# A change to a kernel

A Trainium2 kernel in raw Bass. Each change is traced through the code before it is run; then its result is given, and at the end why.

## The inputs

From the reference program:

~~~python
kernel_name = 'mk_dlrm_tower_d1_rec_r8_3a6445'
~~~

The reference program's inputs, by name, type and shape:

~~~text
dense_ctx: float32 [512, 16]
ids: int32 [512, 39]
tbl_0: float32 [1250, 16]
tbl_1: float32 [1250, 16]
tbl_2: float32 [12500, 16]
tbl_3: float32 [1250, 16]
tbl_4: float32 [125000, 16]
tbl_5: float32 [1250, 16]
tbl_6: float32 [1250, 16]
tbl_7: float32 [12500, 16]
tbl_8: float32 [125000, 16]
tbl_9: float32 [1250, 16]
tbl_10: float32 [125000, 16]
tbl_11: float32 [1000, 16]
tbl_12: float32 [1000, 16]
tbl_13: float32 [125000, 16]
tbl_14: float32 [1000, 16]
tbl_15: float32 [125000, 16]
tbl_16: float32 [1250, 16]
tbl_17: float32 [1250, 16]
tbl_18: float32 [1250, 16]
tbl_19: float32 [125000, 16]
tbl_20: float32 [1250, 16]
tbl_21: float32 [1250, 16]
tbl_22: float32 [12500, 16]
tbl_23: float32 [12500, 16]
tbl_24: float32 [12500, 16]
tbl_25: float32 [12500, 16]
tbl_26: float32 [125000, 16]
tbl_27: float32 [125000, 16]
tbl_28: float32 [1000, 16]
tbl_29: float32 [1000, 16]
tbl_30: float32 [1250, 16]
tbl_31: float32 [125000, 16]
tbl_32: float32 [125000, 16]
tbl_33: float32 [12500, 16]
tbl_34: float32 [1250, 16]
tbl_35: float32 [125000, 16]
tbl_36: float32 [1000, 16]
tbl_37: float32 [12500, 16]
tbl_38: float32 [1250, 16]
W_top1: float32 [272, 512]
b_top1: float32 [512]
W_top2: float32 [512, 256]
b_top2: float32 [256]
W_top3: float32 [256, 1]
L0_rec_W1: float32 [128, 39, 39]
L0_rec_b1: float32 [128]
L0_rec_W2: float32 [128, 128, 39]
L0_rec_b2: float32 [128]
~~~

## The kernel

This version passes the check below. Lines that stand in the diff are not repeated here, as marked.

~~~python
import concourse.bass as bass
from concourse import mybir
from contextlib import ExitStack
TABLES = 39
def build_tower(nc, dense_t, ids, tables, w1_fwd, w1_rev, b1, w2_t, b2, w_top1, b_top1, w_top2,
                b_top2, w_top3, y_out):
    F32, F32R, I32 = mybir.dt.float32, mybir.dt.float32r, mybir.dt.int32
    ALU = mybir.AluOpType
    ACT = mybir.ActivationFunctionType
    AX = mybir.AxisListType.X
    P = 128
    BATCH, FIELDS = ids.shape
    D = tables[0].shape[1]
    S = b1.shape[0]
    BLOCKS = BATCH // P
    TILES = 4
    STEPS_PER_BLOCK = D // TILES
# ... lines 18 to 42 stand in the diff
    DENSE = dense_t.shape[0]
    ctx = ExitStack()
    with ctx:
        def sb(name, shape, dt=F32):
            return ctx.enter_context(nc.sbuf_tensor(name, shape, dt))
        def pb(name, shape):
            return ctx.enter_context(nc.psum_tensor(name, shape, F32))
        def sem(name):
            return ctx.enter_context(nc.semaphore(name))
        ids_sb = sb("ids_sb", [P, BLOCKS * FIELDS], I32)
# ... lines 53 to 60 stand in the diff
        w1r = sb("w1r", [KR, KT, S])
        w1s = sb("w1s", [KR, KT, S])
        w2 = sb("w2", [S, FIELDS * S])
        w2_hi = sb("w2_hi", [S, FIELDS * S], F32R)
        w2_lo = sb("w2_lo", [S, FIELDS * S], F32R)
        b1c = sb("b1c", [S, 1])
        b2r = sb("b2r", [P, S])
# ... lines 68 to 77 stand in the diff
        p1_t = sb("p1_t", [S, BATCH])
        p2_n = sb("p2_n", [P, BLOCKS, S])
        p2_t = sb("p2_t", [S, BATCH])
        dense = sb("dense", [DENSE, BATCH])
        wt1 = sb("wt1", [P, 2, HID1])
        wt1_dense = sb("wt1_dense", [DENSE, HID1])
        wt2 = sb("wt2", [P, C1, HID2])
        wt3 = sb("wt3", [P, C2])
        bt1 = sb("bt1", [P, C1])
        bt2 = sb("bt2", [P, C2])
        hid1 = sb("hid1", [P, C1, BATCH])
        hid2 = sb("hid2", [P, C2, BATCH])
# ... lines 90 to 96 stand in the diff
        w2_in = sem("w2_in")
        bias_in = sem("bias_in")
        mlp_in = sem("mlp_in")
        ones_set = sem("ones_set")
        ident_set = sem("ident_set")
        ids_staged = sem("ids_staged")
        rows_in = sem("rows_in")
        x0_ready = sem("x0_ready")
# ... lines 105 to 113 stand in the diff
        lo_done = sem("lo_done")
        p1_done = sem("p1_done")
        ya_full = sem("ya_full")
        yv_full = sem("yv_full")
        prod_done = sem("prod_done")
        added = sem("added")
        macs = sem("macs")
# ... lines 121 to 126 stand in the diff
        p2t_set = sem("p2t_set")
        h1_full = sem("h1_full")
        h1_set = sem("h1_set")
        h2_full = sem("h2_full")
        h2_set = sem("h2_set")
        y_full = sem("y_full")
        y_set = sem("y_set")
        y_stored = sem("y_stored")
        def x0_scalar(i, q, m):
            return x0[:, bass.ds(i * STEP_X0 + (m * TILES + q), 1)]
        def w2_cols(w, g, n):
            return w[:, GM * g * S:(GM * g + n) * S]
        block = ctx.enter_context(nc.Block())
        @block.sync
# ... lines 141 to 147 stand in the diff
                             src[0:full, :].rearrange("(t p) s -> p t s", p=KR)).then_inc(w1_in, 16)
# ... lines 149 to 154 stand in the diff
            sp.dma_start(wt2[:], w_top2.rearrange("(k p) n -> p k n", p=P)).then_inc(mlp_in, 16)
# ... lines 156 to 161 stand in the diff
        @block.gpsimd
        def _(pool):
            def stage_ids(blk):
                nc.gpsimd.tensor_copy(ids_blk[:], ids_sb[:, bass.ds(blk * FIELDS, FIELDS)]).then_inc(ids_staged, 1)
                pool.wait_ge(ids_staged, blk + 1)
            def gather(fields):
                for f in fields:
                    nc.gpsimd.indirect_dma_start(
                        out=rows[:, f * D:(f + 1) * D], out_offset=None, in_=tables[f],
# ... lines 171 to 198 stand in the diff
                    pool.wait_ge(x0_ready, (blk + 1) * STEPS_PER_BLOCK)
                    stage_ids(blk + 1)
                for k in range(STEPS_PER_BLOCK):
                    for q in range(TILES):
                        add_tile(blk * STEPS_PER_BLOCK + k, q)
                        if gathers and k < GATHER_STEPS:
                            f = (k * TILES + q) * per_tile
                            gather(range(min(f, FIELDS), min(f + per_tile, FIELDS)))
                    if gathers and k == GATHER_STEPS - 1:
                        spread_x0(blk + 1)
            pool.wait_ge(ids_in, 16)
            stage_ids(0)
            gather(range(FIELDS))
            nc.gpsimd.memset(ones[:], 1.0).then_inc(ones_set, 1)
            pool.wait_ge(ones_set, 1)
            nc.gpsimd.affine_select(out=ident[:], in_=ones[:], compare_op=ALU.is_equal, fill=0.0, base=0,
                                    pattern=[[-1, P]], channel_multiplier=1).then_inc(ident_set, 1)
            spread_x0(0)
            block_of_steps(0, True)
# ... lines 218 to 264 stand in the diff
                out = bank[:, 0:n * S]
                hi, lo = x1_hi[:, q * P:(q + 1) * P], x1_lo[:, q * P:(q + 1) * P]
                nc.tensor.matmul(out, hi, w2_cols(w2_hi, g, n), start=True, stop=False)
                nc.tensor.matmul(out, hi, w2_cols(w2_lo, g, n), start=False, stop=False)
                nc.tensor.matmul(out, lo, w2_cols(w2_hi, g, n), start=False, stop=True).then_inc(full, 1)
            def step(i, last):
                for q in range(TILES):
                    if q == 0:
                        pe.wait_ge(lo_done, i * 2 + 1)
                    if q == TILES - 1:
# ... lines 275 to 290 stand in the diff
            with nc.tensor.Fori(1, STEPS - 1) as i:
                step(i, False)
            step(STEPS - 1, True)
# ... lines 294 to 327 stand in the diff
                    act.wait_ge(lo_done, i * 2)
                    act.wait_ge(p1_done, i)
                nc.scalar.activation(x1[:], x1_ps[:], ACT.Relu, bias=b1c[:, 0:1]).then_inc(x1_done, 1)
            def split_hi(i, part):
# ... lines 332 to 373 stand in the diff
            step(0, False)
            with nc.scalar.Fori(1, STEPS - 1) as i:
# ... lines 376 to 405 stand in the diff
                nc.vector.tensor_tensor(x1_lo[:, cols], x1[:, cols], x1_hi[:, cols], ALU.subtract).then_inc(lo_done, 1)
            def sum_x1(i):
                dve.wait_ge(x1_done, i + 1)
                nc.vector.tensor_reduce(p1[:, bass.ds(i * P, P)], x1[:].rearrange("s (q b) -> s b q", b=P),
                                        AX, ALU.add).then_inc(p1_done, 1)
            def mac_group(i, q, k):
                g, n = V_GROUPS[k]
                tile = i * TILES + q
# ... lines 414 to 420 stand in the diff
                    if op == 0:
                        nc.vector.scalar_tensor_tensor(out=half, in0=y, scalar=x, in1=b2r[:], op0=ALU.mult,
                                                       op1=ALU.add).then_inc(macs, 1)
                    elif op == 1:
                        nc.vector.tensor_scalar(half, y, x, None, ALU.mult).then_inc(macs, 1)
                    else:
                        dve.wait_ge(macs, tile * V_OPS + (op - 1))
                        nc.vector.scalar_tensor_tensor(out=half, in0=y, scalar=x, in1=half, op0=ALU.mult,
# ... lines 429 to 451 stand in the diff
                    else:
                        dve.wait_ge(p2_done, tile)
                        nc.vector.scalar_tensor_tensor(out=out, in0=total[:], scalar=0.0, in1=out, op0=ALU.max,
# ... lines 455 to 472 stand in the diff
            dve.wait_ge(w1_in, 16 * 4)
            nc.vector.tensor_tensor(w1s[:, 0:KT - 1, :], w1f[:, 0:KT - 1, :], w1r[:, 0:KT - 1, :],
                                    ALU.add).then_inc(w1_fold, 1)
            dve.wait_ge(w1_fold, 1)
            nc.vector.tensor_copy(w1s[0:FIELDS, 0, :], w1f[0:FIELDS, 0, :])
            nc.vector.tensor_tensor(w1s[0:k_rows[-1], KT - 1, :], w1f[0:k_rows[-1], KT - 1, :],
                                    w1r[0:k_rows[-1], KT - 1, :], ALU.add).then_inc(w1_fold, 1)
# ... lines 480 to 494 stand in the diff
                                    p1[:].rearrange("s (k j b) -> s k b j", k=BLOCKS, b=P),
                                    AX, ALU.add).then_inc(p_sums, 1)
            dve.wait_ge(p2_done, STEPS * TILES)
            nc.vector.tensor_reduce(p2_n[:], p2[:].rearrange("p (k j s) -> p k s j", k=BLOCKS, s=S),
                                    AX, ALU.add).then_inc(p_sums, 1)
def kernel(**inputs):
    import numpy as np
    import concourse.bacc as bacc
    from concourse import mybir as mb
    from concourse.bass_utils import run_bass_kernel_spmd
    fields = TABLES
    shifts = (fields + 1) // 2
    m = np.tile(np.arange(fields), shifts)
    far = (m + np.repeat(np.arange(shifts), fields)) % fields
    w1 = np.asarray(inputs["L0_rec_W1"])
    def columns(a):
        return np.asarray(a).reshape(-1, 128).T
    arrays = {
        "dense_t": np.asarray(inputs["dense_ctx"]).T,
        "ids": inputs["ids"],
        **{f"tbl_{f}": inputs[f"tbl_{f}"] for f in range(fields)},
        "w1_fwd": w1[:, m, far].T,
        "w1_rev": w1[:, far, m].T,
        "b1": inputs["L0_rec_b1"],
        "w2_t": np.asarray(inputs["L0_rec_W2"]).transpose(1, 2, 0).reshape(128, -1),
        "b2": inputs["L0_rec_b2"],
        "w_top1": inputs["W_top1"], "b_top1": columns(inputs["b_top1"]),
        "w_top2": inputs["W_top2"], "b_top2": columns(inputs["b_top2"]),
        "w_top3": columns(inputs["W_top3"]),
    }
    arrays = {k: np.ascontiguousarray(a) for k, a in arrays.items()}
    batch = arrays["ids"].shape[0]
    nc = bacc.Bacc("TRN2", target_bir_lowering=False, num_devices=1)
    aps = {k: nc.dram_tensor(k, a.shape, mb.dt.from_np(a.dtype), kind="ExternalInput").ap() for k, a in arrays.items()}
    tables = [aps.pop(f"tbl_{f}") for f in range(fields)]
    y_out = nc.dram_tensor("y_out", (batch, 1), mb.dt.float32, kind="ExternalOutput").ap()
    build_tower(nc, tables=tables, y_out=y_out, **aps)
    result = run_bass_kernel_spmd(nc, [arrays], core_ids=[0])
    return result.results[0]["y_out"]
~~~

## The check

Each version is built for the chip and then run in the instruction-level simulator with its race detector on. The run must end, and the outputs must be finite and agree with the reference within bounds. A version can fail by a data race, a semaphore race, a deadlock, NaN or inf, wrong values, a read of memory that it has not written, or a refusal by the build. The simulator fills memory that was never written with NaN and refuses most reads of bytes that still belong to an earlier tile.

## Change 1, to the kernel above

~~~diff
--- before.py
+++ after.py
@@ -18,25 +18,34 @@
     STEPS = BLOCKS * STEPS_PER_BLOCK
     SHIFTS = (FIELDS + 1) // 2
     PAIRS = FIELDS * SHIFTS
-    KT = -(-PAIRS // P)
-    KR = 112
+    KS = P // FIELDS
+    KR = KS * FIELDS
+    KT = -(-SHIFTS // KS)
     k_rows = [min(KR, PAIRS - KR * t) for t in range(KT)]
     WIDE = FIELDS + SHIFTS - 1
-    STEP_X0 = WIDE * TILES
-    FD = FIELDS * TILES
+    STEP_X0 = FIELDS * TILES
     NS = TILES * P
+    PAIR = 2
     GM = 4
-    groups = [(g, min(GM, FIELDS - GM * g)) for g in range(-(-FIELDS // GM))]
-    NG = len(groups)
-    V_GROUPS, A_GROUPS = groups[0::2], groups[1::2]
+    KINDS = "AVAVAAVAAV"
+    NG = len(KINDS)
+    groups = [(g, min(GM, FIELDS - GM * g)) for g in range(NG)]
+    V_GROUPS = [x for x in groups if KINDS[x[0]] == "V"]
+    A_GROUPS = [x for x in groups if KINDS[x[0]] == "A"]
     NV, NA = len(V_GROUPS), len(A_GROUPS)
     V_OPS = sum(n for _, n in V_GROUPS)
-    ADDS = NA - 1
-    V_RING, A_RING = 2, 4
-    PROD_RING = 4
-    assert (TILES * NV) % V_RING == 0 and (TILES * NA) % A_RING == 0 and (TILES * NA) % PROD_RING == 0
-    Z_CHUNKS = 5
-    ZS = SHIFTS // Z_CHUNKS
+    ADDS = NA - 2
+    V_RING, A_RING = 4, 3
+    assert (TILES * NV) % V_RING == 0 and (TILES * NA) % A_RING == 0
+    assert KINDS[-1] == "V" and GM * NG >= FIELDS and all(n == GM for _, n in A_GROUPS)
+    T_AT = 1
+    X0T_AT = 3
+    PAIRS_AT = [17 + 2 * t for t in range(KT)]
+    L1_AT = [19 + 2 * t for t in range(KT)]
+    RELU_AT = L1_AT[-1] + 2
+    LO_AT = RELU_AT + 2
+    P1_AT = 11
+    FINISH_AT = [1, 3, 4, 6, 8]
     GATHER_STEPS = 3
     HID1, HID2 = w_top1.shape[1], w_top2.shape[1]
     C1, C2 = HID1 // P, HID2 // P
@@ -53,8 +62,12 @@
         ids_blk = sb("ids_blk", [P, FIELDS], I32)
         rows = sb("rows", [P, FIELDS * D])
         x0 = sb("x0", [P, STEPS * STEP_X0])
-        pairs = sb("pairs", [P, PAIRS * TILES])
-        pairs_t = sb("pairs_t", [KR, KT, NS])
+        x0_step = sb("x0_step", [P, STEP_X0])
+        x0_t = sb("x0_t", [PAIR * FIELDS, TILES // PAIR, P])
+        scratch = nc.dram_tensor("x0_scratch", (WIDE, NS), F32, kind="Internal").ap()
+        near = sb("near", [KR, NS])
+        far = sb("far", [KR, KT, NS])
+        pairs = sb("pairs", [KR, KT, NS])
         ident = sb("ident", [P, P])
         ones = sb("ones", [P, P])
         w1f = sb("w1f", [KR, KT, S])
@@ -68,10 +81,10 @@
         x1 = sb("x1", [S, NS])
         x1_hi = sb("x1_hi", [S, NS], F32R)
         x1_lo = sb("x1_lo", [S, NS], F32R)
-        prod = sb("prod", [P, PROD_RING, GM * S])
+        prod = sb("prod", [P, NA, GM * S])
         psum_g = sb("psum_g", [P, 2, GM * S])
         acc = sb("acc", [P, 2, 2 * S])
-        fold = sb("fold", [P, 2 * S])
+        fold = sb("fold", [P, GM * S])
         total = sb("total", [P, S])
         p1 = sb("p1", [S, STEPS * P])
         p2 = sb("p2", [P, STEPS * S])
@@ -90,7 +103,6 @@
         y_sb = sb("y_sb", [1, BATCH])
         yv = [pb(f"yv{i}", [P, GM * S]) for i in range(V_RING)]
         ya = [pb(f"ya{i}", [P, GM * S]) for i in range(A_RING)]
-        pt = pb("pt", [P, NS])
         x1_ps = pb("x1_ps", [P, NS])
         ids_in = sem("ids_in")
         w1_in = sem("w1_in")
@@ -105,9 +117,12 @@
         w1_fold = sem("w1_fold")
         w2_hi_set = sem("w2_hi_set")
         w2_lo_set = sem("w2_lo_set")
+        x0_staged = sem("x0_staged")
+        x0t_full = sem("x0t_full")
+        x0t_set = sem("x0t_set")
+        scratch_in = sem("scratch_in")
+        factors_in = sem("factors_in")
         pairs_done = sem("pairs_done")
-        pt_full = sem("pt_full")
-        pt_read = sem("pt_read")
         l1_done = sem("l1_done")
         x1_done = sem("x1_done")
         hi_done = sem("hi_done")
@@ -121,6 +136,7 @@
         fold_a = sem("fold_a")
         fold_b = sem("fold_b")
         fold_c = sem("fold_c")
+        fold_d = sem("fold_d")
         p2_done = sem("p2_done")
         p_sums = sem("p_sums")
         p2t_full = sem("p2t_full")
@@ -141,7 +157,6 @@
         def _(sp):
             sp.dma_start(ids_sb[:].rearrange("p (k f) -> p k f", f=FIELDS),
                          ids.rearrange("(k p) f -> p k f", p=P)).then_inc(ids_in, 16)
-            sp.dma_start(w2[:], w2_t).then_inc(w2_in, 16)
             full = KR * (KT - 1)
             for dst, src in ((w1f, w1_fwd), (w1r, w1_rev)):
                 sp.dma_start(dst[:, 0:KT - 1, :],
@@ -149,6 +164,7 @@
                 sp.dma_start(dst[0:k_rows[-1], KT - 1, :], src[full:PAIRS, :]).then_inc(w1_in, 16)
             sp.dma_start(b1c[:], b1.rearrange("(s a) -> s a", a=1)).then_inc(bias_in, 16)
             sp.dma_start(b2r[:], b2.partition_broadcast(P)).then_inc(bias_in, 16)
+            sp.dma_start(w2[:], w2_t).then_inc(w2_in, 16)
             sp.dma_start(dense[:], dense_t).then_inc(mlp_in, 16)
             sp.dma_start(wt1[:], w_top1[0:2 * P, :].rearrange("(k p) n -> p k n", p=P)).then_inc(mlp_in, 16)
             sp.dma_start(wt1_dense[:], w_top1[2 * P:2 * P + DENSE, :]).then_inc(mlp_in, 16)
@@ -156,6 +172,23 @@
             sp.dma_start(wt3[:], w_top3).then_inc(mlp_in, 16)
             sp.dma_start(bt1[:], b_top1).then_inc(mlp_in, 16)
             sp.dma_start(bt2[:], b_top2).then_inc(mlp_in, 16)
+            def spread_factors(i):
+                sp.wait_ge(x0t_set, i + 1)
+                for r in range(PAIR):
+                    to = scratch.rearrange("f (j r b) -> f j r b", r=PAIR, b=P)[:, :, r, :]
+                    of = x0_t[r * FIELDS:(r + 1) * FIELDS]
+                    sp.dma_start(to[0:FIELDS], of).then_inc(scratch_in, 16)
+                    sp.dma_start(to[FIELDS:WIDE], of[0:WIDE - FIELDS]).then_inc(scratch_in, 16)
+                sp.wait_ge(scratch_in, (i + 1) * (32 * PAIR))
+                for j in range(KS):
+                    part = slice(j * FIELDS, (j + 1) * FIELDS)
+                    n = len(range(j, SHIFTS, KS))
+                    src = bass.AP(scratch.tensor, j * NS, [[NS, FIELDS], [KS * NS, n], [1, NS]])
+                    sp.dma_start(near[part, :], scratch[0:FIELDS, :]).then_inc(factors_in, 16)
+                    sp.dma_start(far[part, 0:n, :], src).then_inc(factors_in, 16)
+            spread_factors(0)
+            with nc.sync.Fori(1, STEPS) as i:
+                spread_factors(i)
             sp.wait_ge(y_set, 1)
             sp.dma_start(y_out.rearrange("b a -> a b"), y_sb[:]).then_inc(y_stored, 16)
             sp.wait_ge(y_stored, 16)
@@ -171,28 +204,24 @@
                         in_offset=bass.IndirectOffsetOnAxis(ap=ids_blk[:, f:f + 1], axis=0)).then_inc(rows_in, 16)
             def spread_x0(blk):
                 pool.wait_ge(rows_in, (blk + 1) * (16 * FIELDS))
-                src = rows[:].rearrange("p (f k t) -> p k f t", k=STEPS_PER_BLOCK, t=TILES)
                 n = STEPS_PER_BLOCK * STEP_X0
-                dst = x0[:, bass.ds(blk * n, n)].rearrange("p (k f t) -> p k f t", k=STEPS_PER_BLOCK, t=TILES)
-                for k in range(STEPS_PER_BLOCK):
-                    nc.gpsimd.tensor_copy(dst[:, k, 0:FIELDS], src[:, k])
-                    last = nc.gpsimd.tensor_copy(dst[:, k, FIELDS:WIDE], src[:, k, 0:WIDE - FIELDS])
-                last.then_inc(x0_ready, STEPS_PER_BLOCK)
+                nc.gpsimd.tensor_copy(
+                    x0[:, bass.ds(blk * n, n)].rearrange("p (k f t) -> p k f t", k=STEPS_PER_BLOCK, t=TILES),
+                    rows[:].rearrange("p (f k t) -> p k f t", k=STEPS_PER_BLOCK, t=TILES)
+                ).then_inc(x0_ready, STEPS_PER_BLOCK)
             def add_tile(i, q):
                 tile = i * TILES + q
+                out = psum_g[:, q % 2, :]
                 for j in range(ADDS):
-                    n = A_GROUPS[j + 1][1] * S
-                    slot = (q * NA + j + 1) % PROD_RING
-                    out = psum_g[:, q % 2, 0:n]
                     pool.wait_ge(prod_done, tile * NA + (j + 2))
                     if j == 0:
                         if not (isinstance(i, int) and i == 0 and q < 2):
                             pool.wait_ge(fold_a, tile - 1)
-                        before = prod[:, (q * NA) % PROD_RING, 0:n]
+                        before = prod[:, 0, :]
                     else:
                         pool.wait_ge(added, tile * ADDS + j)
                         before = out
-                    nc.gpsimd.tensor_tensor(out, before, prod[:, slot, 0:n], ALU.add).then_inc(added, 1)
+                    nc.gpsimd.tensor_tensor(out, before, prod[:, j + 1, :], ALU.add).then_inc(added, 1)
             def block_of_steps(blk, gathers):
                 per_tile = -(-FIELDS // (GATHER_STEPS * TILES))
                 if gathers:
@@ -218,47 +247,37 @@
             with nc.gpsimd.Fori(1, BLOCKS - 1) as blk:
                 block_of_steps(blk, True)
             block_of_steps(BLOCKS - 1, False)
-        def pt_at(t):
-            return 2 * t + 1
-        def l1_at(t):
-            return 2 * t + 4
-        def next_step_work(q, g):
-            pos = (q - 1) * NG + g
-            if q in (1, 2):
-                return [("pt", t) for t in range(KT) if pt_at(t) == pos] + \
-                       [("l1", t) for t in range(KT) if l1_at(t) == pos]
-            return []
         @block.tensor
         def _(pe):
-            def transpose_pairs(i, t):
-                pe.wait_ge(pairs_done, (i + 1) * Z_CHUNKS)
-                if not (isinstance(i, int) and i == 0 and t == 0):
-                    pe.wait_ge(pt_read, i * KT + t)
+            def transpose_x0(i):
+                pe.wait_ge(x0_staged, i + 1)
+                if not (isinstance(i, int) and i == 0):
+                    pe.wait_ge(x1_done, i)
+                n = PAIR * FIELDS
+                for j in range(TILES // PAIR):
+                    last = nc.tensor.transpose(x1_ps[0:n, j * P:(j + 1) * P], x0_step[:, j * n:(j + 1) * n], ident[:])
+                last.then_inc(x0t_full, 1)
+            def layer1(i, t):
+                pe.wait_ge(pairs_done, i * KT + (t + 1))
+                if t == 0:
+                    pe.wait_ge(x0t_set, i + 1)
                 n = k_rows[t]
-                src = pairs[:].rearrange("p (k t) -> p t k", t=TILES)
-                for q in range(TILES):
-                    last = nc.tensor.transpose(pt[0:n, q * P:(q + 1) * P], src[:, q, KR * t:KR * t + n], ident[:])
-                last.then_inc(pt_full, 1)
-            def layer1(i, t):
-                pe.wait_ge(pt_read, i * KT + (t + 1))
-                if t == 0 and not (isinstance(i, int) and i == 0):
-                    pe.wait_ge(x1_done, i)
-                n = k_rows[t]
-                last = nc.tensor.matmul(x1_ps[:], w1s[0:n, t, :], pairs_t[0:n, t, :],
+                last = nc.tensor.matmul(x1_ps[:], w1s[0:n, t, :], pairs[0:n, t, :],
                                         start=(t == 0), stop=(t == KT - 1))
                 if t == KT - 1:
                     last.then_inc(l1_done, 1)
             def layer2(i, q, g, n):
                 tile = i * TILES + q
-                k = g // 2
                 static = isinstance(i, int)
-                if g % 2 == 0:
+                if KINDS[g] == "V":
+                    k = V_GROUPS.index((g, n))
                     if not (static and tile * NV + k < V_RING):
                         back = k - V_RING
                         done = sum(m for _, m in V_GROUPS[:back % NV + 1]) + (back // NV) * V_OPS
                         pe.wait_ge(macs, tile * V_OPS + done)
                     bank, full = yv[(q * NV + k) % V_RING], yv_full
                 else:
+                    k = A_GROUPS.index((g, n))
                     if not (static and tile * NA + k < A_RING):
                         pe.wait_ge(prod_done, tile * NA + (k - A_RING + 1))
                     bank, full = ya[(q * NA + k) % A_RING], ya_full
@@ -275,16 +294,16 @@
                         pe.wait_ge(lo_done, i * 2 + 2)
                     for g, n in groups:
                         layer2(i, q, g, n)
-                        for kind, t in ([] if last else next_step_work(q, g)):
-                            (transpose_pairs if kind == "pt" else layer1)(i + 1, t)
+                        at = q * NG + g
+                        if not last and at == T_AT:
+                            transpose_x0(i + 1)
+                        if not last and at in L1_AT:
+                            layer1(i + 1, L1_AT.index(at))
             pe.wait_ge(ident_set, 1)
+            transpose_x0(0)
+            pe.wait_ge(w1_fold, 2)
             for t in range(KT):
-                transpose_pairs(0, t)
-                if t == 0:
-                    pe.wait_ge(w1_fold, 2)
-                if t > 0:
-                    layer1(0, t - 1)
-            layer1(0, KT - 1)
+                layer1(0, t)
             pe.wait_ge(w2_hi_set, 1)
             pe.wait_ge(w2_lo_set, 1)
             step(0, False)
@@ -294,34 +313,41 @@
             pe.wait_ge(mlp_in, 16 * 7)
             pe.wait_ge(p_sums, 2)
             for k in range(BLOCKS):
-                last = nc.tensor.transpose(pt[:, k * P:(k + 1) * P], p2_n[:, k, :], ident[:])
+                last = nc.tensor.transpose(x1_ps[:, k * P:(k + 1) * P], p2_n[:, k, :], ident[:])
             last.then_inc(p2t_full, 1)
             for c in range(C1):
                 cols = slice(c * P, (c + 1) * P)
-                nc.tensor.matmul(ya[c][:], wt1[:, 0, cols], p1_t[:], start=True, stop=False)
-                nc.tensor.matmul(ya[c][:], wt1_dense[:, cols], dense[:], start=False, stop=False)
+                nc.tensor.matmul(yv[c][:], wt1[:, 0, cols], p1_t[:], start=True, stop=False)
+                nc.tensor.matmul(yv[c][:], wt1_dense[:, cols], dense[:], start=False, stop=False)
                 pe.wait_ge(p2t_set, 1)
-                nc.tensor.matmul(ya[c][:], wt1[:, 1, cols], p2_t[:], start=False, stop=True).then_inc(h1_full, 1)
+                nc.tensor.matmul(yv[c][:], wt1[:, 1, cols], p2_t[:], start=False, stop=True).then_inc(h1_full, 1)
             for k in range(C1):
                 pe.wait_ge(h1_set, k + 1)
                 for c in range(C2):
-                    last = nc.tensor.matmul(yv[c][:], wt2[:, k, c * P:(c + 1) * P], hid1[:, k, :],
+                    last = nc.tensor.matmul(ya[c][:], wt2[:, k, c * P:(c + 1) * P], hid1[:, k, :],
                                             start=(k == 0), stop=(k == C1 - 1))
                     if k == C1 - 1:
                         last.then_inc(h2_full, 1)
             for k in range(C2):
                 pe.wait_ge(h2_set, k + 1)
-                last = nc.tensor.matmul(x1_ps[0:1, :], wt3[:, k:k + 1], hid2[:, k, :],
+                last = nc.tensor.matmul(ya[C2][0:1, :], wt3[:, k:k + 1], hid2[:, k, :],
                                         start=(k == 0), stop=(k == C2 - 1))
             last.then_inc(y_full, 1)
         @block.scalar
         def _(act):
-            def copy_pairs(i, t):
-                act.wait_ge(pt_full, i * KT + (t + 1))
-                if t == 0 and not (isinstance(i, int) and i == 0):
-                    act.wait_ge(l1_done, i)
-                n = k_rows[t]
-                nc.scalar.copy(pairs_t[0:n, t, :], pt[0:n, :]).then_inc(pt_read, 1)
+            def stage_x0(i):
+                act.wait_ge(x0_ready, i + 1)
+                if not (isinstance(i, int) and i == 0):
+                    act.wait_ge(x0t_full, i)
+                nc.scalar.copy(x0_step[:].rearrange("p (t f) -> p f t", t=TILES),
+                               x0[:, bass.ds(i * STEP_X0, STEP_X0)].rearrange("p (f t) -> p f t", t=TILES)
+                               ).then_inc(x0_staged, 1)
+            def copy_x0t(i):
+                act.wait_ge(x0t_full, i + 1)
+                if not (isinstance(i, int) and i == 0):
+                    act.wait_ge(scratch_in, i * (32 * PAIR))
+                    act.wait_ge(pairs_done, i * KT)
+                nc.scalar.copy(x0_t[:].rearrange("p j b -> p (j b)"), x1_ps[0:PAIR * FIELDS, 0:TILES // PAIR * P]).then_inc(x0t_set, 1)
             def relu_x1(i):
                 act.wait_ge(l1_done, i + 1)
                 if not (isinstance(i, int) and i == 0):
@@ -332,42 +358,42 @@
                 cols = slice(0, NS - P) if part == 0 else slice(NS - P, NS)
                 act.wait_ge(x1_done, i + 1)
                 if not (isinstance(i, int) and i == 0):
-                    act.wait_ge(ya_full, i * (TILES * NA) - (NA if part == 0 else 0))
+                    act.wait_ge(yv_full, i * (TILES * NV) - (NV if part == 0 else 0))
                 nc.scalar.copy(x1_hi[:, cols], x1[:, cols]).then_inc(hi_done, 1)
             def products(i, q, k):
                 g, n = A_GROUPS[k]
                 tile = i * TILES + q
                 act.wait_ge(ya_full, tile * NA + (k + 1))
-                if not (isinstance(i, int) and tile * NA + k < PROD_RING):
-                    back = k - PROD_RING
-                    act.wait_ge(added, tile * ADDS + ((back // NA) * ADDS + max(back % NA, 1)))
+                if not (isinstance(i, int) and tile == 0):
+                    if k <= ADDS:
+                        act.wait_ge(added, (tile - 1) * ADDS + max(k, 1))
+                    else:
+                        act.wait_ge(fold_a, tile)
                 bank = ya[(q * NA + k) % A_RING]
-                slot = (q * NA + k) % PROD_RING
                 for j in range(n):
-                    last = nc.scalar.activation(prod[:, slot, j * S:(j + 1) * S], bank[:, j * S:(j + 1) * S],
+                    last = nc.scalar.activation(prod[:, k, j * S:(j + 1) * S], bank[:, j * S:(j + 1) * S],
                                                 ACT.Copy, scale=x0_scalar(i, q, GM * g + j))
                 last.then_inc(prod_done, 1)
             def step(i, last):
-                act.wait_ge(x0_ready, i + 1)
+                if not last:
+                    stage_x0(i + 1)
                 for q in range(TILES):
-                    for g, _n in groups:
-                        if g % 2:
-                            products(i, q, g // 2)
-                        if not last:
-                            for kind, t in next_step_work(q, g):
-                                if kind == "pt":
-                                    copy_pairs(i + 1, t)
-                            if (q, g) == (2, 7):
-                                relu_x1(i + 1)
-                            if (q, g) == (3, 1):
-                                split_hi(i + 1, 0)
-                            if (q, g) == (3, NG - 1):
-                                split_hi(i + 1, 1)
+                    for g, n in groups:
+                        if KINDS[g] == "A":
+                            products(i, q, A_GROUPS.index((g, n)))
+                        at = q * NG + g
+                        if not last and at == X0T_AT:
+                            copy_x0t(i + 1)
+                        if not last and at == RELU_AT:
+                            relu_x1(i + 1)
+                            split_hi(i + 1, 0)
+                if not last:
+                    split_hi(i + 1, 1)
+            stage_x0(0)
+            copy_x0t(0)
             act.wait_ge(w2_in, 16)
             nc.scalar.copy(w2_hi[:], w2[:]).then_inc(w2_hi_set, 1)
             act.wait_ge(bias_in, 32)
-            for t in range(KT):
-                copy_pairs(0, t)
             relu_x1(0)
             split_hi(0, 0)
             split_hi(0, 1)
@@ -376,30 +402,26 @@
                 step(i, False)
             step(STEPS - 1, True)
             act.wait_ge(p2t_full, 1)
-            nc.scalar.copy(p2_t[:], pt[:]).then_inc(p2t_set, 1)
+            nc.scalar.copy(p2_t[:], x1_ps[:]).then_inc(p2t_set, 1)
             act.wait_ge(mlp_in, 16 * 7)
             for c in range(C1):
                 act.wait_ge(h1_full, c + 1)
-                nc.scalar.activation(hid1[:, c, :], ya[c][:], ACT.Relu, bias=bt1[:, c:c + 1]).then_inc(h1_set, 1)
+                nc.scalar.activation(hid1[:, c, :], yv[c][:], ACT.Relu, bias=bt1[:, c:c + 1]).then_inc(h1_set, 1)
             for c in range(C2):
                 act.wait_ge(h2_full, c + 1)
-                nc.scalar.activation(hid2[:, c, :], yv[c][:], ACT.Relu, bias=bt2[:, c:c + 1]).then_inc(h2_set, 1)
+                nc.scalar.activation(hid2[:, c, :], ya[c][:], ACT.Relu, bias=bt2[:, c:c + 1]).then_inc(h2_set, 1)
             act.wait_ge(y_full, 1)
-            nc.scalar.copy(y_sb[:], x1_ps[0:1, :]).then_inc(y_set, 1)
+            nc.scalar.copy(y_sb[:], ya[C2][0:1, :]).then_inc(y_set, 1)
         @block.vector
         def _(dve):
-            def multiply_pairs(i, c):
-                if c == 0:
-                    dve.wait_ge(x0_ready, i + 1)
+            def multiply_pairs(i, t):
+                if t == 0:
+                    dve.wait_ge(factors_in, i * (32 * KS) + 32 * KS)
                     if not (isinstance(i, int) and i == 0):
-                        dve.wait_ge(pt_full, i * KT)
-                near = x0[:, bass.ds(i * STEP_X0, FD)]
-                far = x0[:, bass.ds(i * STEP_X0 + c * ZS * TILES, FD)]
-                part = list(near.ap[0])
-                near = bass.AP(near.tensor, near.offset, [part, [0, ZS], [1, FD]])
-                far = bass.AP(far.tensor, far.offset, [part, [TILES, ZS], [1, FD]])
-                out = pairs[:, c * ZS * FD:(c + 1) * ZS * FD].rearrange("p (z f) -> p z f", z=ZS)
-                nc.vector.tensor_tensor(out, near, far, ALU.mult).then_inc(pairs_done, 1)
+                        dve.wait_ge(l1_done, i)
+                n = k_rows[t]
+                nc.vector.tensor_tensor(pairs[0:n, t, :], near[0:n, :], far[0:n, t, :],
+                                        ALU.mult).then_inc(pairs_done, 1)
             def split_lo(i, part):
                 cols = slice(0, NS - P) if part == 0 else slice(NS - P, NS)
                 dve.wait_ge(hi_done, i * 2 + (part + 1))
@@ -414,7 +436,7 @@
                 dve.wait_ge(yv_full, tile * NV + (k + 1))
                 bank = yv[(q * NV + k) % V_RING]
                 for j in range(n):
-                    op = GM * k + j
+                    op = sum(m for _, m in V_GROUPS[:k]) + j
                     half = acc[:, q % 2, (op % 2) * S:(op % 2 + 1) * S]
                     y = bank[:, j * S:(j + 1) * S]
                     x = x0_scalar(i, q, GM * g + j)
@@ -429,23 +451,27 @@
                                                        op1=ALU.add).then_inc(macs, 1)
             def finish_tile(i, q, part):
                 tile = i * TILES + q
+                begun = isinstance(i, int) and tile == 0
                 if part == 0:
                     dve.wait_ge(added, (tile + 1) * ADDS)
-                    if not (isinstance(i, int) and tile == 0):
-                        dve.wait_ge(fold_c, tile)
-                    g = psum_g[:, q % 2, :]
-                    nc.vector.tensor_tensor(fold[:], g[:, 0:2 * S], g[:, 2 * S:4 * S], ALU.add).then_inc(fold_a, 1)
+                    dve.wait_ge(prod_done, (tile + 1) * NA)
+                    if not begun:
+                        dve.wait_ge(fold_d, tile)
+                    nc.vector.tensor_tensor(fold[:], psum_g[:, q % 2, :], prod[:, NA - 1, :], ALU.add).then_inc(fold_a, 1)
                 if part == 1:
                     dve.wait_ge(fold_a, tile + 1)
-                    dve.wait_ge(macs, (tile + 1) * V_OPS)
-                    nc.vector.tensor_tensor(fold[:], fold[:], acc[:, q % 2, :], ALU.add).then_inc(fold_b, 1)
+                    nc.vector.tensor_tensor(fold[:, 0:2 * S], fold[:, 0:2 * S], fold[:, 2 * S:4 * S], ALU.add).then_inc(fold_b, 1)
                 if part == 2:
                     dve.wait_ge(fold_b, tile + 1)
-                    if not (isinstance(i, int) and tile == 0):
-                        dve.wait_ge(p2_done, tile)
-                    nc.vector.tensor_tensor(total[:], fold[:, 0:S], fold[:, S:2 * S], ALU.add).then_inc(fold_c, 1)
+                    dve.wait_ge(macs, (tile + 1) * V_OPS)
+                    nc.vector.tensor_tensor(fold[:, 0:2 * S], fold[:, 0:2 * S], acc[:, q % 2, :], ALU.add).then_inc(fold_c, 1)
                 if part == 3:
                     dve.wait_ge(fold_c, tile + 1)
+                    if not begun:
+                        dve.wait_ge(p2_done, tile)
+                    nc.vector.tensor_tensor(total[:], fold[:, 0:S], fold[:, S:2 * S], ALU.add).then_inc(fold_d, 1)
+                if part == 4:
+                    dve.wait_ge(fold_d, tile + 1)
                     out = p2[:, bass.ds(i * S, S)]
                     if q == 0:
                         nc.vector.tensor_scalar(out, total[:], 0.0, None, ALU.max).then_inc(p2_done, 1)
@@ -455,18 +481,21 @@
                                                        op1=ALU.add).then_inc(p2_done, 1)
             def step(i, first, last):
                 for q in range(TILES):
-                    for k in range(NV):
-                        mac_group(i, q, k)
-                        if k >= 1:
+                    for g, n in groups:
+                        if KINDS[g] == "V":
+                            mac_group(i, q, V_GROUPS.index((g, n)))
+                        at = q * NG + g
+                        if g in FINISH_AT:
+                            part = FINISH_AT.index(g)
                             if q > 0:
-                                finish_tile(i, q - 1, k - 1)
+                                finish_tile(i, q - 1, part)
                             elif not first:
-                                finish_tile(i - 1, TILES - 1, k - 1)
-                        if q == 0 and not last:
-                            multiply_pairs(i + 1, k)
-                        if (q, k) == (1, 0):
+                                finish_tile(i - 1, TILES - 1, part)
+                        if at == P1_AT:
                             sum_x1(i)
-                        if (q, k) == (3, 1) and not last:
+                        if not last and at in PAIRS_AT:
+                            multiply_pairs(i + 1, PAIRS_AT.index(at))
+                        if not last and at == LO_AT:
                             split_lo(i + 1, 0)
                 if not last:
                     split_lo(i + 1, 1)
@@ -480,15 +509,15 @@
             dve.wait_ge(w2_hi_set, 1)
             nc.vector.tensor_tensor(w2_lo[:], w2[:], w2_hi[:], ALU.subtract).then_inc(w2_lo_set, 1)
             dve.wait_ge(bias_in, 32)
-            for c in range(Z_CHUNKS):
-                multiply_pairs(0, c)
+            for t in range(KT):
+                multiply_pairs(0, t)
             split_lo(0, 0)
             split_lo(0, 1)
             step(0, True, False)
             with nc.vector.Fori(1, STEPS - 1) as i:
                 step(i, False, False)
             step(STEPS - 1, False, True)
-            for part in range(4):
+            for part in range(len(FINISH_AT)):
                 finish_tile(STEPS - 1, TILES - 1, part)
             dve.wait_ge(p1_done, STEPS)
             nc.vector.tensor_reduce(p1_t[:].rearrange("s (k b) -> s k b", b=P),
~~~

### Trace

1. Inventory, in diff order.
- Constants: pair tiles `KR`/`KT`, `STEP_X0`, groups by `KINDS`, rings, position tables.
- Buffers: `x0_step`, `x0_t`, DRAM `scratch`, `near`, `far`, `pairs`; `prod` gets `NA` slots, `fold` widens, bank `pt` goes.
- Semaphores: `x0_staged`, `x0t_full`, `x0t_set`, `scratch_in`, `factors_in`, `fold_d` come; `pt_full`, `pt_read` go.
- SP: the `w2` load moves; `spread_factors` is added per step.
- Pool: one `spread_x0` copy; `add_tile` uses fixed slots.
- PE: `transpose_x0`, `layer1` from `pairs`, `layer2` rings, tail banks.
- ACT: `stage_x0`, `copy_x0t`, `split_hi` waits, `products` waits, tail.
- DVE: `multiply_pairs` from `near`/`far`, op index, five-part finish, positions.

2. Numbers. FIELDS = 39, SHIFTS = 20, PAIRS = 780. KS = 3, KR = 117, KT = 7, `k_rows` = six of 117, then 78. WIDE = 58 and STEP_X0 = 156. A groups are 0,2,4,5,7,8 (NA = 6); V groups are 1,3,6,9 (NV = 4) with sizes 4,4,4,3, so V_OPS = 15 and ADDS = 4. The asserts give 16 % 4 = 0, 24 % 3 = 0, last kind V, 40 >= 39, and every A group of size 4. PSUM holds 4 + 3 + 1 = 8 banks, the 8 there are.

3. Does SBUF still fit? Additions against the old `pairs` and `pairs_t` come to about 10.4 KiB per partition, while `x0` shrinks by 76*4 = 304 bytes per step. STEPS = BLOCKS*D/4 = 16; only at 36 steps or more would the total fall, and below that the `x0`, `p1` and `p2` buffers are small themselves. No space fault is seen.

4. Is the pair order right? Weight row z*39+m pairs m with m+z. Tile t, partition j*39+f is z = 3t+j. The `far` source is `bass.AP(scratch.tensor, j * NS, [[NS, FIELDS], [KS * NS, n], [1, NS]])`, which is scratch row j+f+3t, at most 38+19 = 57, inside 58. n is 7, 7, 6. Slot 6 of j=2 is never written, but `n = k_rows[t]` = 78 stops before partition 78. `near` covers all 117 rows. Rows 39..57 of scratch repeat fields 0..18, the wrap needed. Shift 0 stays in partitions 0..38 of tile 0, where `w1s` takes `w1f` alone.

5. Is the transposed layout right? `stage_x0` turns f,t into t,f. Transpose j takes 78 columns, tiles 2j and 2j+1, into `x1_ps[0:78, j*128...]`; `x0_t` copies 256 columns. The scratch view `(j r b)` at r places tile 2j+r at column (2j+r)*128, for both halves. Engine operands start at partition 0; only DMAs start at 39 or 78. The values agree.

6. Who guards `x1_ps`? `transpose_x0(i)` waits `x1_done` i, the relu of step i-1. ACT reads after `x0t_full` i+1. `layer1` with t=0 waits `x0t_set` i+1 before its start matmul. Each pass is closed, on the same bank, so PE and ACT never meet there. Two transposes in one bank clear only bits; the Trainium skill's PSUM page says data survive such a clear.

7. Can SP overwrite `scratch`, `near`, `far` or `x0_t` too early? In step i, four writes give 64 = 32*PAIR, and SP waits the full total before reading scratch, as the Trainium skill's DMA page requires, since issue order on a queue does not order a read after an earlier write. Six reads give 96 = 32*KS, and DVE waits i*96+96. `copy_x0t(i)` waits `scratch_in` i*64 (old `x0_t` read) and `pairs_done` i*7. Those multiplies had waited `factors_in` i*96, so old scratch reads and old `near`/`far` reads are over before `x0t_set` i+1 lets SP go. For i=1: 64, 7, 96; i=63 works alike. No next-step increment can fill a current wait.

8. `pairs`: DVE waits `l1_done` i at t=0, so step i-1's matmuls are over; PE waits `pairs_done` i*7+t+1. `x0_step`: ACT waits `x0t_full` i, PE waits `x0_staged` i+1. Closed.

9. Removed waits on `x0_ready`. ACT's step lost its own, but `stage_x0(i)` waited i+1 before step i, the last step included. DVE reads `x0` scalars after `yv_full`, which depends on x1(i), hence on that staging. Pool's single copy has three free dims (k, f, t) and increments after all of it.

10. Product slots. At tile T, k=0 and k=1 wait `added` (T-1)*4+1, whose add reads slots 0 and 1; k=4 waits all 4; k=5 waits `fold_a` T, whose op reads `prod[:, NA - 1, :]`. Pool j=3 waits T*6+5 and reads slot 4. `psum_g` reuse waits `fold_a` T-1, the fold of T-2. DVE part 0 waits `added` (T+1)*4 and `prod_done` (T+1)*6.

11. PSUM rings. A, k=0 waits `prod_done` 6T-2, the reader of three groups before. V, k=0: back=-4, done=4-15=-11, so `macs` (T-1)*15+4; k=3 gives 15T. Both exact. Accumulator ops: op 2 waits one completion; last op is 14; `half` alternates, and both halves are folded.

12. Finish chain: `fold_a`, `fold_b`, `fold_c`, `fold_d`, `p2_done` each guard the next read on DVE; the next tile's part 0 waits `fold_d` T before rewriting `fold`, and `total` waits `p2_done` T. `acc` is reused only after part 3 has waited `fold_c`. The final loop runs all five parts.

13. x1 splitting. `split_hi(i+1, 0)` waits `yv_full` (i+1)*16-4, the end of tile 2, whose last group is V; PE matmuls complete in order, so A groups are covered. Part 1 waits the whole step. `relu_x1` keeps `lo_done` and `p1_done`, the latter from position 11. `split_lo` follows `hi_done`, hence the same reads.

14. Is there a cycle? Start: Pool spreads, ACT stages, PE transposes after `ident_set`, ACT copies, SP distributes, DVE multiplies, PE runs seven matmuls. ACT does not need `w2` first. Steady: PE transposes at 1, ACT copies at 3, DVE multiplies at 17..29, PE consumes at 19..31, ACT relus at 33, DVE splits at 35. Every dependency points to an earlier position. ACT's k=5 needs `fold_a` at DVE's g=1 of the same tile, which needs only the former tile's products. At a block edge Pool has spread the next block after its third step. SP finishes steps 1..STEPS-1 before waiting `y_set`.

15. Tail. `x1_ps` is free after `p_sums` 2. Hidden layer 1 uses `yv[c]`, four banks as `ya` had; layer 2 uses `ya[c]`, and the output `ya[C2]`. The former code indexed two `yv` banks by C2, so C2 <= 2 and index 2 exists. All macs and products precede `p_sums`.

16. Forecast: no fault was found. The riskiest access is the rewriting of DRAM `scratch` while older factor reads could be in flight; `act.wait_ge(pairs_done, i * KT)` before `x0t_set` closes it. What remains is builder acceptance of the SP loop and internal DRAM tensor, where nothing printed objects.

Verdict before the run: it passes the check (chance of passing: 86 in 100).

### Result

The version passed the check.

## Why change 1 passed

A near version failed with a data race:

~~~text
RaceCondition: Single-core race (core 0)
WRITE(x1_hi) without proper synchronization with prior op READ(x1_hi) which is PE instruction #137, but this WRITE is only synchronized with PE instructions through #135.
Prior Instruction I-1609 :  PE Matmult out=[dt.float32@yv3_set:[[512, 128], [1, 384]]] in=[dt.float32r@w2_lo_set+4608:[[4992, 128], [1, 384]], dt.float32r@x1_hi_set+384:[[512, 128], [1, 128]]] start_tensor_calc=False stop_tensor_calc=False tile_size=(128, 128) tile_position=(0, 0) 
Current Instruction I-2282 : ACT TensorCopy wait:S[ya_full]>=24 out=[dt.float32r@x1_hi_set+384:[[512, 128], [1, 128]]] in=[dt.float32@x1_set+384:[[512, 128], [1, 128]]]  update:S[hi_done]++1
~~~

From that version to this one:

~~~diff
--- before.py
+++ after.py
@@ -38,5 +38,5 @@
     V_RING, A_RING = 4, 3
     assert (TILES * NV) % V_RING == 0 and (TILES * NA) % A_RING == 0
-    assert GM * NG >= FIELDS and all(n == GM for _, n in A_GROUPS)
+    assert KINDS[-1] == "V" and GM * NG >= FIELDS and all(n == GM for _, n in A_GROUPS)
     T_AT = 1
     X0T_AT = 3
@@ -359,5 +359,5 @@
                 act.wait_ge(x1_done, i + 1)
                 if not (isinstance(i, int) and i == 0):
-                    act.wait_ge(ya_full, i * (TILES * NA) - (NA if part == 0 else 0))
+                    act.wait_ge(yv_full, i * (TILES * NV) - (NV if part == 0 else 0))
                 nc.scalar.copy(x1_hi[:, cols], x1[:, cols]).then_inc(hi_done, 1)
             def products(i, q, k):
~~~

The easiest place to break was the overwrite of `x1_hi` in `split_hi`. Both V and A groups read `x1_hi` in their matmuls. With `KINDS = "AVAVAAVAAV"` the last group of every tile is group 9, a V group, which increments `yv_full`. The last `ya_full` increment comes from group 8.

The wait is `act.wait_ge(yv_full, i * (TILES * NV) - (NV if part == 0 else 0))`. For i = 1 it asks for 12 in part 0 (tiles 0 to 2 done) and 16 in part 1. Matmuls complete in program order, as the Trainium skill's TensorE page states, so group 9's completion covers the A groups too.

The near version waited for `ya_full` at 24. Its message names the pair: I-1609 (PE #137) reads `x1_hi_set+384` and writes `yv3_set` with width 384, which is group 9 with three fields of tile 3. I-2282 overwrites the same columns, ordered only through #135, likely the last matmul of group 8. A count covers only the matmuls up to the one that increments it; that follows from the code and the message.

In the kernel before the change, A groups were `groups[1::2]`, so group 9 was an A group and `ya_full` was enough. The assert `KINDS[-1] == "V"` now ties the group order to the wait.

The trace in hindsight. The forecast was right. Step 13 decided it: it took part 0 to "the end of tile 2, whose last group is V" and used the in-order completion of matmuls. That is the line the near version lacked, though step 16 ranked the `scratch` reuse as riskier.

Recounted: 32*PAIR = 64, 32*KS = 96, A ring 6T-2, V ring (T-1)*15+4, SBUF growth 10672 bytes against 304 bytes saved per step.

"i=63 works alike" in step 7 assumes more steps than there are: the printed shapes give STEPS = 16, so i ends at 15. Step 3 gave no full SBUF total; the result settles that doubt for the build, together with step 16's doubt about the SP loop and the internal DRAM tensor. A run on the chip was not run.

To carry over. When matmul groups are redistributed between two completion semaphores, find the last group that reads the shared operand and check that each overwrite waits, itself or through a chain of waits, on a semaphore that this group or a later matmul increments, at a count that includes it.
